# A change to a kernel

A Trainium2 kernel in raw Bass. Each change is traced through the code before it is run; then its result is given, and at the end why.

## The inputs

From the reference program:

~~~python
kernel_name = 'mk_gps_d2_gnn_r32_ae08c1'
~~~

The reference program's inputs, by name, type and shape:

~~~text
x: float32 [3125, 256]
src: int32 [50000]
dst: int32 [50000]
L0_gnn_theta_w: float32 [256, 256]
L0_gnn_theta_b: float32 [256]
L0_gnn_phi_w: float32 [256, 256]
L0_gnn_phi_b: float32 [256]
L0_mix_w_qkv: float32 [256, 768]
L0_mix_b_qkv: float32 [768]
L0_mix_norm_g: float32 [256]
L0_mix_norm_b: float32 [256]
L0_mix_w_fc1: float32 [256, 768]
L0_mix_b_fc1: float32 [768]
L0_mix_w_fc2: float32 [768, 256]
L0_mix_b_fc2: float32 [256]
L0_ffn_Wr: float32 [256, 8]
L0_ffn_br: float32 [8]
L0_ffn_W1: float32 [8, 256, 256]
L0_ffn_b1: float32 [8, 256]
L0_ffn_g1: float32 [8, 256]
L0_ffn_be1: float32 [8, 256]
L0_ffn_m1: float32 [8, 256]
L0_ffn_v1: float32 [8, 256]
L0_ffn_W2: float32 [8, 256, 256]
L0_ffn_b2: float32 [8, 256]
L0_ffn_g2: float32 [8, 256]
L0_ffn_be2: float32 [8, 256]
L0_ffn_m2: float32 [8, 256]
L0_ffn_v2: float32 [8, 256]
L0_ffn_Wo: float32 [8, 256, 256]
L0_ffn_bo: float32 [8, 256]
L1_gnn_W1l: float32 [256, 256]
L1_gnn_b1l: float32 [256]
L1_gnn_W1r: float32 [256, 256]
L1_gnn_W2l: float32 [256, 256]
L1_gnn_b2l: float32 [256]
L1_gnn_W2r: float32 [256, 256]
L1_gnn_W3l: float32 [256, 256]
L1_gnn_b3l: float32 [256]
L1_gnn_W3r: float32 [256, 256]
L1_mix_t: float32 [4]
L1_mix_w_qkv: float32 [256, 384]
L1_mix_mem_kv: float32 [2, 4, 32, 4]
L1_mix_w_out: float32 [128, 256]
L1_mix_b_out: float32 [256]
L1_mix_g_out: float32 [256]
L1_mix_g_pre: float32 [256]
L1_ffn_attention_mask: float32 [8, 1, 1, 128]
L1_ffn_wr: float32 [256, 1]
L1_ffn_br: float32 [1]
L1_ffn_w1: float32 [256, 1024]
L1_ffn_b1: float32 [1024]
L1_ffn_w2: float32 [1024, 256]
L1_ffn_b2: float32 [256]
~~~

## The kernel

This version passes the check below. Parts that the changes do not touch are left out, as marked.

~~~python
from contextlib import ExitStack
import concourse.bass as bass
from concourse import mybir
F32 = mybir.dt.float32
F16 = mybir.dt.float16
BF16 = mybir.dt.bfloat16
I32 = mybir.dt.int32
ALU = mybir.AluOpType
ACT = mybir.ActivationFunctionType
AX = mybir.AxisListType
N = 3125
E = 50000
D = 256
P = 128
KH = D // P
B = 125
NB = N // B
T = 448
NT = -(-N // T)
NP = NT * T
EC = E // B
WS = 64.0
WC = 4
# ... lines 24 to 29 stand in the diff
NEXP = 8
HID1 = 4 * D
TOPK = int(0.5 * N) - 1
BIG = 3.3895313892515355e38
ROUND = 12582912.0
class Steps:
    def __init__(self, eng, sem):
        self.eng, self.sem, self.base, self.n = eng, sem, 0, 0
    def __call__(self, ins):
        self.n += 1
        ins.then_inc(self.sem, 1)
        self.eng.wait_ge(self.sem, self.base + self.n)
    def turn(self, t, per_turn):
        self.base, self.n = t * per_turn, 0
# ... lines 44 to 47 left out
    def sb(self, name, shape, dt=F32):
        return self.enter_context(self.nc.sbuf_tensor(f"{self.stage}_{name}", shape, dt))
    def sem(self, name):
        self.sems.append(self.nc.alloc_semaphore(f"{self.stage}_{name}"))
        return self.sems[-1]
# ... lines 53 to 56 left out
        return super().__exit__(*error)
def constants(nc, c):
# ... lines 59 to 65 stand in the diff
            @block.gpsimd
            def _(pool):
                nc.gpsimd.iota(row_i[:], [[1, P]], base=0, channel_multiplier=0).then_inc(made, 1)
                nc.gpsimd.iota(col_i[:], [[0, 1]], base=0, channel_multiplier=1).then_inc(made, 1)
                nc.gpsimd.iota(c.spare[:], [[B, WC]], base=N * NP, channel_multiplier=1).then_inc(made, 1)
# ... lines 71 to 88 left out
def cols(t, width=T):
    return bass.ds(t * width, width)
def half(h):
    return slice(h * P, (h + 1) * P)
def edges_and_nodes(nc, c, src, dst, x, dram, w, loads):
    A = EC // 100
# ... lines 95 to 104 stand in the diff
        lo = s.sb("lo", [B, EC])
        free = c.a.rearrange("p k n -> p (k n)")
        oh_hi = free[0:B, 0:EC * NB // 2].bitcast(BF16).rearrange("p (e n) -> p e n", n=NB)
        free = free[:, EC * NB // 2:]
# ... lines 109 to 111 left out
        deg = s.sb("deg", [B, NB])
        tot = s.sb("tot", [B, NB])
        off = s.sb("off", [B, NB])
        last = s.sb("last", [B, NB])
# ... lines 116 to 129 left out
        mx = s.sb("mx", [P, KH])
        sm = s.sb("sm", [P, KH])
# ... lines 132 to 138 stand in the diff
        hot_used = s.sem("onehot_used")
        deg_ready = s.sem("deg_ready")
# ... lines 141 to 144 left out
        stored = s.sem("edges_stored")
# ... lines 146 to 149 left out
        view = lambda a: a.rearrange("(a c p) -> c a p", c=100, p=B)
# ... lines 151 to 154 left out
        turned, taken = s.sem("turned"), s.sem("taken")
# ... lines 156 to 162 left out
        assert NH == NB
        with nc.Block() as block:
            @block.sync
            def _(sp):
# ... lines 167 to 189 stand in the diff
                pool.wait_ge(z_ready, 1)
                for j in range(NB):
                    nc.gpsimd.dma_start(dram.adj[B * j:B * (j + 1), :], zero[:]).then_inc(zeroed, 16)
                nc.gpsimd.dma_start(dram.adj[N:N + 1, :], zero[0:1, :]).then_inc(zeroed, 16)
                pool.wait_ge(zeroed, 16 * (NB + 1))
            @block.scalar
            def _(act):
                act.wait_ge(var_ready, 1)
                nc.scalar.activation(sd[:], mv[:, :, 1], ACT.Sqrt, bias=c.eps5[0:B, 0:1]).then_inc(sd_ready, 1)
                for g, n in groups:
                    for k, (out, h) in enumerate(((c.xT, 0), (c.xT, 1), (c.yn, 0), (c.yn, 1))):
                        act.wait_ge(turned, 4 * g + k + 1)
                        nc.scalar.copy(out[:, h, 4 * B * g:4 * B * g + n * B], ps[k][:, 0:n * B]).then_inc(taken, 1)
                for j in range(NB):
                    act.wait_ge(b_done, j + 1)
                    nc.scalar.copy(xt[:, j, :], ps[j % 4][0:B, 0:D]).then_inc(b_out, 1)
                act.wait_ge(att_v, 2)
                nc.scalar.activation(att[:], gs[:], ACT.Exp).then_inc(att_a, 1)
            @block.vector
# ... lines 209 to 228 stand in the diff
                step(ins)
                for j in range(NB):
# ... lines 231 to 239 stand in the diff
                step(v.reciprocal(rs[:], sd[:]))
                for j in range(NB):
                    v.tensor_scalar(xn[:, j, 0:D], xt[:, j, :], mv[:, j, 0:1], rs[:, j:j + 1],
                                    ALU.subtract, ALU.mult).then_inc(xn_ready, 1)
                dve.wait_ge(w.loaded, w.total)
                v.tensor_tensor(wb[:], w.phi[:], w.theta[:], ALU.subtract).then_inc(wb_ready, 1)
# ... lines 246 to 249 left out
                for g in range(NH):
# ... lines 251 to 256 left out
                    v.tensor_tensor(oh_lo[:, g % 2], lo[:, g * HOT:(g + 1) * HOT].unsqueeze(2).to_broadcast([B, HOT, B]),
                                    c.row_b[:].unsqueeze(1).to_broadcast([B, HOT, B]), ALU.is_equal).then_inc(hot_ready, 1)
                dve.wait_ge(hot_used, NH)
                step(v.tensor_copy(deg[:], ps[7][0:B, 0:NB]))
# ... lines 261 to 267 stand in the diff
                v.tensor_copy(gram[:, 1, P:D + 1], ps[5][:, P:D + 1]).then_inc(gram_out, 1)
# ... lines 269 to 274 left out
                step(v.tensor_tensor_scan(off[:], tot[:], tot[:], 0.0, ALU.add, ALU.max))
                step(v.tensor_tensor(off[:], off[:], tot[:], ALU.subtract))
# ... lines 277 to 283 stand in the diff
                v.tensor_copy(rr[:], ps[2][0:1, 0:D]).then_inc(att_v, 1)
# ... lines 285 to 309 left out
            @block.tensor
# ... lines 311 to 320 stand in the diff
                    for k, (a, h) in enumerate(((xt, 0), (xt, 1), (xn, 0), (xn, 1))):
# ... lines 322 to 325 left out
                        ins.then_inc(turned, 1)
                pe.wait_ge(taken, 4 * G4)
                pe.wait_ge(wb_ready, 1)
                for j in range(NB):
# ... lines 330 to 338 left out
                    pe.wait_ge(hot_ready, j + 1)
# ... lines 340 to 345 left out
                mm(ps[7][0:B, P:P + NB], c.ones[0:B, 0:B], deg[:], start=True, stop=True).then_inc(cum, 1)
                pe.wait_ge(rd, 1)
                nc.tensor.transpose(ps[7][0:NB, 2 * P:2 * P + B], rdeg[:], c.ident[0:B, 0:B]).then_inc(rdt, 1)
                pe.wait_ge(gram_out, 1)
                nc.tensor.transpose(ps[6][:, D:D + P], gram[:, 0, P:D], c.ident[:])
# ... lines 351 to 356 stand in the diff
                    for k in range(KH):
                        mm(ps[h][:, 0:D], gram[:, k, half(h)], w.qkv[:, k, 2 * D:3 * D], start=(k == 0), stop=False)
                    mm(ps[h][:, 0:D], csum[0:1, half(h)], w.bqkv_row[0:1, 2 * D:3 * D], start=False, stop=True)
                for k in range(KH):
                    mm(ps[2][0:1, 0:D], gram[:, k, D:D + 1], w.qkv[:, k, 2 * D:3 * D], start=(k == 0), stop=False)
                mm(ps[2][0:1, 0:D], cnt[0:1, 0:1], w.bqkv_row[0:1, 2 * D:3 * D], start=False, stop=True).then_inc(att_pe, 1)
                pe.wait_ge(att_v, 1)
                for h in range(KH):
                    for k in range(KH):
                        mm(ps[3 + h][:, 0:D], w.qkv[:, k, D + h * P:D + (h + 1) * P], uu[:, k, :], start=(k == 0), stop=False)
                    ins = mm(ps[3 + h][:, 0:D], w.bqkv_row[0:1, D + h * P:D + (h + 1) * P], rr[0:1, :], start=False, stop=True)
                ins.then_inc(att_pe, 1)
                pe.wait_ge(att_v, 3)
                for h in range(KH):
# ... lines 371 to 386 stand in the diff
        dup = s.sb("dup", [B, WC * EARLY])
        q = s.sb("q", [P, KH, T])
        sx = s.sb("sx", [P, KH, T])
        cen = s.sb("cen", [P, KH, T])
        sd = s.sb("sd", [P, T])
# ... lines 392 to 460 stand in the diff
                        for h in range(KH):
                            ins = product(nc, ps[6 + h][:, 0:T], [w.qkv[:, i, half(h)] for i in range(KH)], tile)
                        ins.then_inc(pe_done, 1)
                    elif k == 1:
                        pe_wait(act_done, ACT_N, 1)
                        for h in range(KH):
                            ins = product(nc, ps[6 + h][:, 0:T], [w.theta[:, i, half(h)] for i in range(KH)], tile)
                        ins.then_inc(pe_done, 1)
                    elif k == 2:
                        pe_wait(own, DVE_N, 3)
                        for h in range(KH):
                            ins = product(nc, ps[6 + h][:, 0:T], [c.attT[:, h, :]], [q[:, h, :]])
                        ins.then_inc(pe_done, 1)
                    elif k == 3:
                        pe_wait(own, DVE_N, 5)
                        product(nc, ps[6][:, 0:T], [c.mean_w[:]] * KH, [sx[:, i, :] for i in range(KH)]).then_inc(pe_done, 1)
                    elif k == 4:
                        pe_wait(act_done, ACT_N, 2)
                        product(nc, ps[7][:, 0:T], [c.mean_w[:]] * KH, [hid[:, i, :] for i in range(KH)]).then_inc(pe_done, 1)
                    elif 6 <= k < 6 + M1:
                        m = k - 6
                        if m == 0:
                            pe_wait(own, DVE_N, 12)
                        if m >= 2:
                            pe_wait(act_done, ACT_N, 3 + m - 1)
                        product(nc, ps[6 + m % 2][:, 0:T], [w.fc1[:, i, m * P:(m + 1) * P] for i in range(KH)],
                                [hn[:, i, :] for i in range(KH)]).then_inc(pe_done, 1)
                    elif k >= 6 + M1:
                        h = k - 6 - M1
# ... lines 490 to 514 stand in the diff
                        for h in range(KH):
                            ins = a(q[:, h, :], ps[6 + h][:, 0:T], ACT.Identity, bias=w.bq[:, h:h + 1])
                        ins.then_inc(act_done, 1)
                    elif k == 3:
                        act.wait_ge(own, t * DVE_N + 7)
                        a(hid[:, 0:KH, :], cen[:], ACT.Square).then_inc(act_done, 1)
                    elif k == 4:
                        act.wait_ge(pe_done, t * PE_N + 5)
                        a(sd[:], ps[7][:, 0:T], ACT.Sqrt, bias=c.eps5[:, 0:1]).then_inc(act_done, 1)
                    elif 6 <= k < 6 + M1:
# ... lines 525 to 562 stand in the diff
                            step(v.tensor_tensor(cen[:, h, :], sx[:, h, :], ps[6][:, 0:T], ALU.subtract))
                    elif k == 5:
                        dve.wait_ge(act_done, t * ACT_N + 3)
                        step(v.reciprocal(sd[:], sd[:]))
                        for h in range(KH):
                            step(v.tensor_tensor(cen[:, h, :], cen[:, h, :], sd[:], ALU.mult))
# ... lines 569 to 599 stand in the diff
                               ALU.is_equal, ALU.mult, accum_out=c.cnt[:, at]).then_inc(counted, 1)
# ... lines 601 to 609 left out
def add_cells(nc, c, dram, pool, first, last, made=None):
    for n in range(first, last):
        if made and n >= EARLY and (n - EARLY) % NEXP == 0:
            pool.wait_ge(made, (n - EARLY) // NEXP + 1)
        if n:
            pool.wait_ge(c.added, 16 * WC * n)
        for j in range(WC):
            k = WC * n + j
            nc.gpsimd.indirect_dma_start(dram.adj_flat, bass.IndirectOffsetOnAxis(ap=c.cell_idx[:, k:k + 1], axis=0),
                                         c.cell_val[:, k:k + 1], None, compute_op=ALU.add).then_inc(c.added, 16)
    if last == NW:
        pool.wait_ge(c.added, 16 * WC * NW)
def join_max(nc, c, dram, w, plan, parts):
# ... lines 623 to 628 stand in the diff
        G4 = -(-NB // 4)
        bn_sd, high = s.sem("bn_sd"), s.sem("high")
        with nc.Block() as block:
# ... lines 632 to 637 stand in the diff
            def _(act):
# ... lines 639 to 644 left out
            def _(pool):
                for j in range(NB):
                    nc.gpsimd.indirect_dma_start(m[:, j, :], None, dram.runs[:, :],
                                                 bass.IndirectOffsetOnAxis(ap=c.last_idx[:, j:j + 1], axis=0)).then_inc(got[j], 16)
                add_cells(nc, c, dram, pool, 0, 2)
            @block.vector
            def _(dve):
# ... lines 652 to 657 stand in the diff
                    step(v.reciprocal(sv, sv))
                    step(v.tensor_tensor(w.scale[:, i], g, sv, ALU.mult))
                    step(v.tensor_tensor(b, b, m_, ALU.subtract))
                    step(v.tensor_tensor(b, b, w.scale[:, i], ALU.mult))
                    step(v.tensor_tensor(w.shift[:, i], b, be, ALU.add))
                    step(v.tensor_scalar(w.scale[:, i], w.scale[:, i], 1.0 / WS, None, ALU.mult))
                v.tensor_scalar(w.bo[:], w.bo[:], WS, None, ALU.mult)
                for g in range(G4 + 1):
# ... lines 666 to 672 stand in the diff
                            split_low(nc, dve, parts, high, range(i, i + 1))
                    if g >= 1:
                        f = g - 1
                        n = min(4, NB - 4 * f) * B
                        at = slice(4 * B * f, 4 * B * f + n)
# ... lines 678 to 697 stand in the diff
    terms = [z for (ah, al), (bh, bl) in zip(lhs, rhs) for z in ((ah, bh), (ah, bl), (al, bh))]
    for i, (a, b) in enumerate(terms):
        ins = nc.tensor.matmul(out, a, b, start=(start and i == 0), stop=(stop and i == n - 1))
    return ins
def split_high(nc, act, parts, high):
    for src, hi, lo, loaded, total in parts:
        act.wait_ge(loaded, total)
        nc.scalar.activation(hi, src, ACT.Copy, scale=WS).then_inc(high, 1)
def split_low(nc, dve, parts, high, which=None):
    for n in (range(len(parts)) if which is None else which):
        src, hi, lo, _, _ = parts[n]
# ... lines 709 to 722 left out
        ins = nc.tensor.matmul(out, a, b, start=(k == 0), stop=(k == len(lhs) - 1))
    return ins
def norm(nc, c, n, beside=None, loads=()):
    G4 = -(-NB // WC)
    with Scope(nc, f"norm{n}") as s:
        sq = s.sb("sq", [P, 2, KH, WE])
        sd, rs = s.sb("sd", [B, 2, WC]), s.sb("rs", [B, 2, WC])
        ps, out = c.ps, c.yn
        mean_done, var_done, spread = s.sem("mean_done"), s.sem("var_done"), s.sem("spread")
# ... lines 732 to 734 left out
        at = lambda g: slice(WE * g, WE * g + size(g) * B)
# ... lines 736 to 811 left out
def gate(nc, c, w, dram, parts, beside):
    with Scope(nc, "gate") as s:
# ... lines 814 to 816 left out
        ps = c.ps
# ... lines 818 to 820 left out
        turned, copied, stored = s.sem("wg_turned"), s.sem("wg_copied"), s.sem("wg_stored")
# ... lines 822 to 871 left out
def experts(nc, c, w, dram, made, beside):
    assert NT * NEXP == NW - EARLY
    with Scope(nc, "experts") as s:
# ... lines 875 to 877 left out
        krow = s.sb("krow", [B, 2, WE])
        junk = s.sb("junk", [B, 2, WE], F16)
        cell, dup = s.sb("cell", [B, WC * NEXP]), s.sb("dup", [B, WC * NEXP])
        krow_in = [s.sem(f"krow_in{b}") for b in range(2)]
        counted, own_c = s.sem("counted"), s.sem("cell_steps")
# ... lines 883 to 885 left out
        ps = c.ps
# ... lines 887 to 892 left out
        with nc.Block() as block:
# ... lines 894 to 896 left out
            def _(sp):
                def keys(n, b):
                    at = bass.ds(WE * EARLY + n * WE, WE)
                    sp.dma_start(krow[:, b, :], dram.keys[at].partition_broadcast(B)).then_inc(krow_in[b], 16)
# ... lines 901 to 914 left out
            def back(t, e, lag):
                return not (isinstance(t, int) and t == 0 and e < lag), (e - lag) % K, K * t + e - lag
            @block.tensor
            def _(pe):
# ... lines 919 to 932 left out
                def last(t, e, n):
# ... lines 934 to 1033 left out
def mix1(nc, c, w, qT, ctx, beside=None):
    with Scope(nc, "mix1") as s:
# ... lines 1036 to 1048 left out
        ps = c.ps
        at = lambda t: slice(t * T, (t + 1) * T)
# ... lines 1051 to 1053 left out
        rs_ready, spread = s.sem("rs_ready"), s.sem("spread")
# ... lines 1055 to 1062 left out
        with nc.Block() as block:
# ... lines 1064 to 1153 left out
            def _(pe):
                mm = nc.tensor.matmul
# ... lines 1156 to 1214 left out
def sage(nc, c, w, dram, layer, mix=None):
    SG = 5
    JG = NB // SG
    MPE, MACT, MDVE = 3, 2, 10
    with Scope(nc, f"sage{layer}") as s:
# ... lines 1220 to 1224 left out
        ps = c.ps
# ... lines 1226 to 1233 left out
        DVE_N = 6
        with nc.Block() as block:
            @block.sync
            def _(sp):
                def load(t, g):
                    rows = dram.adj[B * JG * g:B * JG * (g + 1), cols(t)]
# ... lines 1240 to 1247 left out
            def _(pe):
                mm = nc.tensor.matmul
# ... lines 1250 to 1350 left out
def ffn1(nc, c, w, dram, out):
    M1 = HID1 // P
    with Scope(nc, "ffn1") as s:
# ... lines 1354 to 1357 left out
        junk = s.sb("junk", [B, 2, N], BF16)
# ... lines 1359 to 1366 left out
        ps = c.ps
# ... lines 1368 to 1370 left out
        turned, copied = s.sem("o_turned"), [s.sem(f"o_copied{k}") for k in range(2)]
        stored = [s.sem(f"o_stored{k}") for k in range(8)]
        at = lambda t: slice(t * T, (t + 1) * T)
        with nc.Block() as block:
# ... lines 1375 to 1469 left out
            def _(dve):
# ... lines 1471 to 1502 left out
                for t in range(NT):
                    dve.wait_ge(y_out, KH * t + KH + 1)
                    step(v.tensor_tensor(y[:, :, at(t)], y[:, :, at(t)], sel[:, at(t)].unsqueeze(1).to_broadcast([P, KH, T]), ALU.mult))
                    v.tensor_tensor(c.xT[:, :, at(t)], c.xT[:, :, at(t)], y[:, :, at(t)], ALU.add).then_inc(fin, 1)
                for j in range(1, NB, 2):
                    dve.wait_ge(turned, j + 1)
                    if j >= 8:
                        dve.wait_ge(stored[j % 8], 16 * (j // 8))
                    v.tensor_copy(ob[:, j % 8, :], ps[j % 8][0:B, 0:D]).then_inc(copied[1], 1)
# ... lines 1512 to 1515 left out
def build(nc, i, out):
    dram = Names()
    internal = lambda name, shape, dt=F32: nc.dram_tensor(name, shape, dt, kind="Internal").ap()
# ... lines 1519 to 1527 stand in the diff
    with Scope(nc, "all") as s:
        c = Names()
        c.ps = [s.enter_context(nc.psum_tensor(f"bank{b}", [P, 512], F32)) for b in range(8)]
        c.spare = s.sb("spare", [P, WC], I32)
# ... lines 1532 to 1534 left out
        c.ident = s.sb("ident", [P, P])
        c.upto = s.sb("upto", [P, P])
        c.before = s.sb("before", [B, 2 * WE - B], F16)
# ... lines 1538 to 1542 left out
        c.ones = s.sb("ones", [P, P])
        c.mean_w = s.sb("mean_w", [P, P])
        c.eps5 = s.sb("eps5", [P, 1])
        c.eps3 = s.sb("eps3", [P, 1])
# ... lines 1547 to 1553 stand in the diff
        c.a = s.sb("a", [P, KH, NP])
        c.attT = s.sb("attT", [P, KH, P])
        constants(nc, c)
# ... lines 1557 to 1562 stand in the diff
            w.tb, w.pb, w.bq, w.ng, w.nb, w.b2 = (g.sb(n, [P, KH]) for n in ("tb", "pb", "bq", "ng", "nb", "b2"))
            w.b1 = g.sb("b1", [P, HID0 // P])
            loads = [
# ... lines 1566 to 1631 left out
def kernel(**a):
# ... lines 1633 to 1636 left out
    col = lambda v: v.reshape(-1, P).T
# ... lines 1638 to 1663 left out
~~~

## The check

Each version is built for the chip and then run in the instruction-level simulator with its race detector on. The run must end, and the outputs must be finite and agree with the reference within bounds. A version can fail by a data race, a semaphore race, a deadlock, NaN or inf, wrong values, a read of memory that it has not written, or a refusal by the build. The simulator fills memory that was never written with NaN and refuses most reads of bytes that still belong to an earlier tile.

## Change 1, to the kernel above

~~~diff
--- before.py
+++ after.py
@@ -24,6 +24,9 @@
 WE = WC * B
 NW = EC // WC
 EARLY = 44
+L = E // B
+RING, WB = 32, 8
+NONE = B
 HEADS0, HD0 = 4, 64
 HEADS1, HD1, MEM = 4, 32, 4
 HID0 = 3 * D
@@ -59,7 +62,7 @@
     with Scope(nc, "constants") as s:
         row_i = s.sb("row_i", [P, P], I32)
         col_i = s.sb("col_i", [P, 1], I32)
-        col_f = s.sb("col_f", [P, 1])
+        col_f = c.col
         made = s.sem("iota_made")
         own = s.sem("const_steps")
         with nc.Block() as block:
@@ -95,10 +98,12 @@
     with Scope(nc, "start") as s:
         src_r = s.sb("src_r", [100, A, B], I32)
         dst_r = s.sb("dst_r", [100, A, B], I32)
-        prev_r = s.sb("prev_r", [100, A, B], I32)
         f_r = s.sb("f_r", [100, 3, A, B])
-        same = prev_r[:].bitcast(F32)
-        reset = s.sb("reset", [100, A, B], BF16)
+        dst_p = s.sb("dst_p", [B, L], I32)
+        ends = s.sb("ends", [1, 2, B], I32)
+        rst_row = s.sb("rst_row", [1, 2, B])
+        part = s.sb("part", [B, 2, NB])
+        carry_t = s.sb("carry_t", [NB, B])
         dst_c = s.sb("dst_c", [B, EC])
         hi = s.sb("hi", [B, EC])
         hi_r = s.sb("hi_r", [B, EC])
@@ -132,7 +137,8 @@
         att = s.sb("att", [P, KH, P])
         ps = c.ps
         edges_in = s.sem("edges_loaded")
-        prev0 = s.sem("prev_cleared")
+        keep_in, rst_ready, rst_done = s.sem("keep_loaded"), s.sem("carry_reset_ready"), s.sem("carry_reset_spread")
+        no_carry, part_ready, part_turned, part_out = s.sem("no_carry_ready"), s.sem("carry_row_ready"), s.sem("carry_row_turned"), s.sem("carry_row_out")
         rows_ready = s.sem("rows_ready")
         cols_turned, cols_out = s.sem("cols_turned"), s.sem("cols_out")
         hot_ready = s.sem("onehot_ready")
@@ -167,23 +173,27 @@
                 with nc.allow_non_contiguous_dma(reason="rows of 500 bytes, blocks of 128 rows of weights"):
                     sp.dma_start(src_r[:], view(src)).then_inc(edges_in, 16)
                     sp.dma_start(dst_r[:], view(dst)).then_inc(edges_in, 16)
-                    sp.wait_ge(prev0, 1)
-                    sp.dma_start(prev_r[0:1, 0, 1:B], dst[0:B - 1].rearrange("(o p) -> o p", o=1)).then_inc(edges_in, 16)
-                    sp.dma_start(prev_r[1:100, 0, :], dst[B - 1:B - 1 + 99 * B].rearrange("(c p) -> c p", p=B)).then_inc(edges_in, 16)
-                    sp.dma_start(prev_r[:, 1:A, :], dst[100 * B - 1:E - 1].rearrange("(a c p) -> c a p", c=100, p=B)).then_inc(edges_in, 16)
+                    runs_of = lambda a: a.rearrange("(p k) -> p k", k=L)
+                    sp.dma_start(c.src_idx[:], runs_of(src)).then_inc(keep_in, 16)
+                    sp.dma_start(dst_p[:], runs_of(dst)).then_inc(keep_in, 16)
+                    for n, k in enumerate((0, L - 1)):
+                        sp.dma_start(ends[0:1, n, :], runs_of(dst)[:, k:k + 1].rearrange("p k -> k p")).then_inc(keep_in, 16)
                     sp.dma_start(xt[:], x.rearrange("(j p) f -> p j f", p=B)).then_inc(x_in, 16)
                     for to, from_ in loads:
                         sp.dma_start(to, from_).then_inc(w.loaded, 16)
-                    sp.wait_ge(rows_ready, 2)
+                    sp.wait_ge(rows_ready, 1)
                     sp.dma_start(view(dram.keys), f_r[:, 2]).then_inc(stored, 16)
-                    sp.dma_start(view(dram.reset), reset[:]).then_inc(stored, 16)
+                    sp.wait_ge(no_carry, 1)
+                    sp.dma_start(dram.runs[E:E + 1, :], c.carry[NONE:NONE + 1, :]).then_inc(stored, 16)
                     for j in range(NB):
                         sp.wait_ge(b_out, j + 1)
                         sp.dma_start(dram.rows[B * j:B * (j + 1), :], xt[:, j, :]).then_inc(b_stored, 16)
                     sp.wait_ge(rdo, 1)
                     sp.dma_start(dram.rdeg[0:N].rearrange("(a p) -> a p", p=B), rdeg_t[:]).then_inc(stored, 16)
                     sp.dma_start(dram.rdeg[N:NP].rearrange("(o p) -> o p", o=1), c.ones[0:1, 0:NP - N]).then_inc(stored, 16)
-                    sp.wait_ge(stored, 64)
+                    sp.wait_ge(part_out, 1)
+                    sp.dma_start(dram.carry.rearrange("(a p) -> a p", p=B), carry_t[:]).then_inc(stored, 16)
+                    sp.wait_ge(stored, 80)
                     sp.wait_ge(b_stored, 16 * NB)
             @block.gpsimd
             def _(pool):
@@ -209,20 +219,28 @@
             def _(dve):
                 step = Steps(dve, own)
                 v = nc.vector
-                v.memset(prev_r[:], -1).then_inc(prev0, 1)
+                v.memset(c.carry[:], -BIG).then_inc(no_carry, 1)
                 v.memset(zero[:], 0.0).then_inc(z_ready, 1)
                 v.memset(c.xT[:, :, N:NP], 0.0)
                 v.memset(c.yn[:, :, N:NP], 0.0)
                 v.memset(cnt[:], float(N))
                 step(v.memset(xn[:, :, D:D + 1], 1.0))
-                dve.wait_ge(edges_in, 80)
+                dve.wait_ge(edges_in, 32)
                 v.tensor_copy(f_r[:, 0], src_r[:])
                 step(v.tensor_copy(f_r[:, 1], dst_r[:]))
                 step(v.scalar_tensor_tensor(f_r[:, 2], f_r[:, 0], float(NP), f_r[:, 1], ALU.mult, ALU.add))
                 dve.sem_inc(rows_ready, 1)
-                step(v.tensor_tensor(same[:], dst_r[:], prev_r[:], ALU.is_equal))
-                step(v.tensor_scalar(same[:], same[:], 2.0, 1.0, ALU.mult, ALU.subtract))
-                v.tensor_scalar(reset[:], same[:], BIG, None, ALU.mult).then_inc(rows_ready, 1)
+                dve.wait_ge(keep_in, 64)
+                v.memset(w.keep[:, 0:1], 0.0)
+                v.memset(rst_row[0:1, 0, 0:1], 0.0)
+                v.tensor_tensor(w.keep[:, 1:L], dst_p[:, 1:L], dst_p[:, 0:L - 1], ALU.is_equal)
+                v.tensor_tensor(rst_row[0:1, 1, :], ends[0:1, 0, :], ends[0:1, 1, :], ALU.is_equal)
+                step(v.tensor_tensor(rst_row[0:1, 0, 1:B], ends[0:1, 0, 1:B], ends[0:1, 1, 0:B - 1], ALU.is_equal))
+                step(v.tensor_scalar(w.keep[:], w.keep[:], 2.0, 1.0, ALU.mult, ALU.subtract))
+                v.tensor_scalar(w.keep[:], w.keep[:], BIG, None, ALU.mult)
+                step(v.tensor_tensor(rst_row[0:1, 0, :], rst_row[0:1, 0, :], rst_row[0:1, 1, :], ALU.mult))
+                step(v.tensor_scalar(rst_row[0:1, 0, :], rst_row[0:1, 0, :], 2.0, 1.0, ALU.mult, ALU.subtract))
+                v.tensor_scalar(rst_row[0:1, 0, :], rst_row[0:1, 0, :], BIG, None, ALU.mult).then_inc(rst_ready, 1)
                 dve.wait_ge(x_in, 16)
                 for j in range(NB):
                     ins = v.bn_stats(stats[:, j, :], xt[:, j, :])
@@ -231,9 +249,10 @@
                     ins = v.bn_aggr(mv[:, j, :], stats[:, j, :])
                 ins.then_inc(var_ready, 1)
                 dve.wait_ge(cols_turned, 1)
-                v.tensor_copy(c.src_idx[:], ps[0][0:B, 0:EC])
                 v.tensor_copy(c.key_c[:], ps[2][0:B, 0:EC])
                 step(v.tensor_copy(dst_c[:], ps[1][0:B, 0:EC]))
+                dve.wait_ge(rst_done, 1)
+                step(v.tensor_copy(w.reset[:], ps[3][:, 0:B]))
                 dve.sem_inc(cols_out, 1)
                 dve.wait_ge(sd_ready, 1)
                 dve.wait_ge(var_ready, 1)
@@ -261,7 +280,6 @@
                 v.tensor_scalar(c.has[:], deg[:], 0.0, None, ALU.is_gt)
                 v.tensor_scalar(rdeg[:], deg[:], 1.0, None, ALU.max).then_inc(deg_ready, 1)
                 dve.wait_ge(deg_ready, 1)
-                step(v.tensor_scalar(c.lack[:], c.has[:], 1.0, BIG, ALU.subtract, ALU.mult))
                 v.reciprocal(rdeg[:], rdeg[:]).then_inc(rd, 1)
                 dve.wait_ge(gram_done, 1)
                 v.tensor_copy(gram[:, 0, :], ps[4][:, 0:D + 1])
@@ -277,7 +295,19 @@
                 step(v.tensor_tensor(last[:], off[:], ps[7][0:B, 0:NB], ALU.add))
                 v.tensor_copy(rdeg_t[:], ps[7][0:NB, 2 * P:2 * P + B]).then_inc(rdo, 1)
                 step(v.tensor_scalar(last[:], last[:], 1.0, 0.0, ALU.subtract, ALU.max))
+                step(v.tensor_scalar(part[:, 0], last[:], (L - 1) / 2.0, 1.0 / L, ALU.subtract, ALU.mult))
+                step(v.tensor_scalar(part[:, 0], part[:, 0], ROUND, None, ALU.add))
+                step(v.tensor_scalar(part[:, 0], part[:, 0], ROUND, None, ALU.subtract))
+                step(v.tensor_tensor(off[:], last[:], deg[:], ALU.subtract))
+                step(v.scalar_tensor_tensor(part[:, 1], part[:, 0], float(L), off[:], ALU.mult, ALU.subtract))
+                step(v.tensor_scalar(part[:, 1], part[:, 1], 1.0, None, ALU.is_gt))
+                step(v.scalar_tensor_tensor(part[:, 0], part[:, 0], float(NONE + 1), part[:, 1], ALU.subtract, ALU.mult))
+                v.tensor_scalar(part[:, 0], part[:, 0], float(NONE), None, ALU.add).then_inc(part_ready, 1)
+                step(v.scalar_tensor_tensor(last[:], last[:], float(E), c.has[:], ALU.subtract, ALU.mult))
+                step(v.tensor_scalar(last[:], last[:], float(E), None, ALU.add))
                 step(v.tensor_copy(c.last_idx[:], last[:]))
+                dve.wait_ge(part_turned, 1)
+                v.tensor_copy(carry_t[:], ps[7][0:NB, 3 * P:3 * P + B]).then_inc(part_out, 1)
                 dve.wait_ge(att_pe, 1)
                 v.tensor_copy(uu[:, 0, :], ps[0][:, 0:D])
                 v.tensor_copy(uu[:, 1, :], ps[1][:, 0:D])
@@ -311,10 +341,12 @@
             def _(pe):
                 mm = nc.tensor.matmul
                 pe.wait_ge(rows_ready, 1)
-                for k in range(3):
+                for k in (1, 2):
                     for a in range(A):
                         ins = nc.tensor.transpose(ps[k][0:B, 100 * a:100 * (a + 1)], f_r[:, k, a, :], c.ident[0:100, 0:100])
                 ins.then_inc(cols_turned, 1)
+                pe.wait_ge(rst_ready, 1)
+                mm(ps[3][:, 0:B], c.ones[0:1, :], rst_row[0:1, 0, :], start=True, stop=True).then_inc(rst_done, 1)
                 pe.wait_ge(cols_out, 1)
                 for g, n in groups:
                     pe.wait_ge(xn_ready, 4 * g + n)
@@ -351,6 +383,8 @@
                 for h in range(KH):
                     ins = nc.tensor.transpose(ps[6][0:1, half(h)], gram[:, h, D:D + 1], c.ident[:])
                 ins.then_inc(gram_done, 1)
+                pe.wait_ge(part_ready, 1)
+                nc.tensor.transpose(ps[7][0:NB, 3 * P:3 * P + B], part[:, 0], c.ident[0:B, 0:B]).then_inc(part_turned, 1)
                 pe.wait_ge(gram_out, 2)
                 pe.wait_ge(b_out, NB)
                 for h in range(KH):
@@ -371,16 +405,13 @@
                     ins = nc.tensor.transpose(ps[h][:, 0:P], att[:, h, :], c.ident[:])
                 ins.then_inc(att_pe, 1)
 def edges_and_mix0(nc, c, dram, w):
-    SLOTS = NW // NT
-    SETS = SLOTS // 2
-    COUNTS = (0, 1, 7, 9, 11, 12)
-    assert SLOTS == 14 and len(COUNTS) * NT + 2 == EARLY and N * NP + WE < 1 << 24
+    COUNTS = WC * EARLY
+    AT = [57 * t + 4 * k + 1 for t in range(NT) for k in range(14)]
+    assert N * NP + WE < 1 << 24 and L == EC and E == B * L and L % WB == 0 and RING % WB == 0
     M1 = HID0 // P
+    NBAT, BATS = L // WB, RING // WB
     with Scope(nc, "mix0") as s:
-        got = [s.sb(f"got{i}", [B, D]) for i in range(SETS * WC)]
-        rst = s.sb("rst", [P, 2, WE], BF16)
-        scan = s.sb("scan", [P, 2, KH, WE])
-        back = s.sb("back", [B, 2, WC, D])
+        ring = s.sb("ring", [B, RING, D])
         krow = s.sb("krow", [B, 2, WE])
         junk = s.sb("junk", [B, 2, WE], F16)
         cell = s.sb("cell", [B, WC * EARLY])
@@ -392,69 +423,47 @@
         hn = s.sb("hn", [P, KH, T])
         hid = s.sb("hid", [P, M1, T])
         ab = s.sb("ab", [P, KH])
+        full = s.sb("full", [P, KH, B])
         ps = c.ps
-        gathered = [s.sem(f"gathered{i}") for i in range(SETS * WC)]
-        rst_in = [s.sem(f"rst_in{b}") for b in range(2)]
+        gathered = [s.sem(f"gathered{i}") for i in range(RING)]
         krow_in = [s.sem(f"krow_in{b}") for b in range(2)]
-        stored = [s.sem(f"run_stored{b}") for b in range(2)]
-        turned, scanned, turned_back, copied = s.sem("turned"), s.sem("scanned"), s.sem("turned_back"), s.sem("copied")
+        stored = [s.sem(f"run_stored{b}") for b in range(BATS)]
+        scanned, ends_turned, ends_scanned, ends_back = s.sem("scanned"), s.sem("ends_turned"), s.sem("ends_scanned"), s.sem("ends_back")
         counted, own_c = s.sem("counted"), s.sem("count_steps")
         pe_done, act_done, own = s.sem("mix_pe"), s.sem("mix_act"), s.sem("mix_steps")
         PE_N, ACT_N, DVE_N = 7 + M1, 3 + M1, 14
-        runs = dram.runs.rearrange("(w c p) f -> w p c f", c=WC, p=B)
+        runs = dram.runs[0:E, :].rearrange("(p k) f -> p k f", k=L)
+        at = lambda t: slice(t * T, (t + 1) * T)
         with nc.Block() as block:
             @block.gpsimd
             def _(pool):
-                for n in range(NW):
-                    for j in range(WC):
-                        if n >= SETS:
-                            pool.wait_ge(turned, WC * (n - SETS) + j + 1)
-                        i, k = WC * (n % SETS) + j, WC * n + j
-                        nc.gpsimd.indirect_dma_start(got[i][:, :], None, dram.rows[:, :],
-                                                     bass.IndirectOffsetOnAxis(ap=c.src_idx[:, k:k + 1], axis=0)).then_inc(gathered[i], 16)
+                for k in range(L):
+                    if k >= RING and k % WB == 0:
+                        n = (k - RING) // WB
+                        pool.wait_ge(stored[n % BATS], 16 * (n // BATS + 1))
+                        pool.wait_ge(scanned, WB * (n + 1) + 2)
+                    nc.gpsimd.indirect_dma_start(ring[:, k % RING, :], None, dram.rows[:, :],
+                                                 bass.IndirectOffsetOnAxis(ap=c.src_idx[:, k:k + 1], axis=0)).then_inc(gathered[k % RING], 16)
             @block.sync
             def _(sp):
-                def store(n, b):
-                    sp.wait_ge(copied, 2 * n + 4)
-                    sp.dma_start(runs[bass.ds(n, 1)].rearrange("o p c f -> (o p) c f"), back[:, b]).then_inc(stored[b], 16)
-                for b in range(2):
-                    sp.sem_inc(stored[b], 16)
-                    sp.wait_ge(scanned, 2)
-                    sp.dma_start(rst[:, b, :], dram.reset[b * WE:(b + 1) * WE].partition_broadcast(P)).then_inc(rst_in[b], 16)
-                    sp.dma_start(krow[:, b, :], dram.keys[b * WE:(b + 1) * WE].partition_broadcast(B)).then_inc(krow_in[b], 16)
-                with sp.Fori(0, NT) as t:
-                    for k in range(SLOTS):
-                        n, b = SLOTS * t + k, k % 2
-                        store(n, b)
-                        sp.dma_start(rst[:, b, :], dram.reset[bass.ds((n + 2) * WE, WE)].partition_broadcast(P)).then_inc(rst_in[b], 16)
-                        if k - 1 in COUNTS:
-                            r = COUNTS.index(k - 1)
-                            q = len(COUNTS) * t + r + 2
-                            sp.dma_start(krow[:, r % 2, :], dram.keys[bass.ds(q * WE, WE)].partition_broadcast(B)).then_inc(krow_in[r % 2], 16)
-                for b in range(2):
-                    store(NW - 2 + b, b)
-                for b in range(2):
-                    sp.wait_ge(stored[b], 16 * (NW // 2 + 1))
+                def keys(n):
+                    sp.dma_start(krow[:, n % 2, :], dram.keys[n * WE:(n + 1) * WE].partition_broadcast(B)).then_inc(krow_in[n % 2], 16)
+                keys(0)
+                keys(1)
+                asked = 2
+                for n in range(NBAT):
+                    sp.wait_ge(scanned, WB * (n + 1) + 1)
+                    sp.dma_start(runs[:, WB * n:WB * (n + 1), :], ring[:, WB * (n % BATS):WB * (n % BATS + 1), :]).then_inc(stored[n % BATS], 16)
+                    while asked < EARLY and COUNTS * WB * (n + 1) // L >= WC * (asked - 1):
+                        sp.wait_ge(counted, WC * (asked - 1) + 2)
+                        keys(asked)
+                        asked += 1
+                for b in range(BATS):
+                    sp.wait_ge(stored[b], 16 * len(range(b, NBAT, BATS)))
             @block.tensor
             def _(pe):
-                def forward(n, b, i, loads):
-                    pe.wait_ge(scanned, 2 * n + 2)
-                    for j in range(WC):
-                        pe.wait_ge(gathered[WC * i + j], 16 * loads)
-                        for h in range(KH):
-                            ins = nc.tensor.transpose(ps[2 * b + h][:, B * j:B * (j + 1)], got[WC * i + j][:, half(h)], c.ident[0:B, 0:B])
-                        ins.then_inc(turned, 1)
-                def backward(n, b):
-                    pe.wait_ge(scanned, 2 * n + 6)
-                    pe.wait_ge(copied, 2 * n + 2)
-                    for j in range(WC):
-                        for h in range(KH):
-                            at = D * (j % 2) + P * h
-                            ins = nc.tensor.transpose(ps[4 + j // 2][0:B, at:at + P], scan[:, b, h, B * j:B * (j + 1)], c.ident[:])
-                        if j % 2:
-                            ins.then_inc(turned_back, 1)
                 def piece(t, k):
-                    tile = [c.yn[:, i, cols(t)] for i in range(KH)]
+                    tile = [c.yn[:, i, at(t)] for i in range(KH)]
                     pe_wait = lambda sem, per, n: pe.wait_ge(sem, t * per + n)
                     if k == 0:
                         pe_wait(own, DVE_N, 1)
@@ -490,25 +499,20 @@
                         pe_wait(act_done, ACT_N, 3 + M1)
                         product(nc, ps[6 + h][:, 0:T], [w.fc2[:, m, half(h)] for m in range(M1)],
                                 [hid[:, m, :] for m in range(M1)]).then_inc(pe_done, 1)
-                pe.sem_inc(turned_back, 4)
-                forward(0, 0, 0, 1)
-                with pe.Fori(0, NT) as t:
-                    for k in range(SLOTS):
-                        forward(SLOTS * t + k + 1, (k + 1) % 2, (k + 1) % SETS, 2 * t + (k + 1) // SETS + 1)
+                for t in range(NT):
+                    for k in range(14):
                         piece(t, k)
-                        backward(SLOTS * t + k, k % 2)
-                for n in range(SLOTS * NT, NW):
-                    if n + 1 < NW:
-                        forward(n + 1, (n + 1) % 2, (n + 1) % SETS, (n + 1) // SETS + 1)
-                    backward(n, n % 2)
+                pe.wait_ge(scanned, L + 1)
+                for h in range(KH):
+                    ins = nc.tensor.transpose(ps[h][:, 0:B], ring[:, (L - 1) % RING, half(h)], c.ident[0:B, 0:B])
+                ins.then_inc(ends_turned, 1)
+                pe.wait_ge(ends_scanned, KH)
+                for h in range(KH):
+                    ins = nc.tensor.transpose(ps[2][0:B, half(h)], full[:, h, :], c.ident[:])
+                ins.then_inc(ends_back, 1)
             @block.scalar
             def _(act):
                 a = nc.scalar.activation
-                def copy(n, b):
-                    act.wait_ge(stored[b], 8 * (n - b) + 16)
-                    for i in range(2):
-                        act.wait_ge(turned_back, 2 * n + 5 + i)
-                        nc.scalar.copy(back[:, b, 2 * i:2 * i + 2, :], ps[4 + i][0:B, 0:2 * D]).then_inc(copied, 1)
                 def piece(t, k):
                     if k == 0:
                         act.wait_ge(pe_done, t * PE_N + 1)
@@ -525,38 +529,33 @@
                         m = k - 6
                         act.wait_ge(pe_done, t * PE_N + 6 + m)
                         a(hid[:, m, :], ps[6 + m % 2][:, 0:T], ACT.Gelu, bias=w.b1[:, m:m + 1]).then_inc(act_done, 1)
-                act.sem_inc(copied, 2)
-                with act.Fori(0, NT) as t:
-                    for k in range(SLOTS):
+                for t in range(NT):
+                    for k in range(14):
                         piece(t, k)
-                        copy(SLOTS * t + k, k % 2)
-                for n in range(SLOTS * NT, NW):
-                    copy(n, n % 2)
+                act.wait_ge(ends_back, 1)
+                nc.scalar.copy(c.carry[0:B, :], ps[2][0:B, 0:D])
             @block.vector
             def _(dve):
                 v = nc.vector
                 step = Steps(dve, own)
-                def scans(n, b):
-                    dve.wait_ge(rst_in[b], 8 * (n - b) + 16)
-                    dve.wait_ge(turned, WC * n + WC)
-                    dve.wait_ge(turned_back, 2 * n + 2)
-                    for h in range(KH):
-                        dve.wait_ge(scanned, 2 * n + 3 + h)
-                        v.tensor_tensor_scan(scan[:, b, h, :], rst[:, b, :], ps[2 * b + h][:, 0:WE],
-                                             scan[:, 1 - b, h, WE - 1:WE], ALU.min, ALU.max).then_inc(scanned, 1)
-                def count(n, b):
-                    dve.wait_ge(krow_in[b], 8 * (n - b) + 16)
-                    count_equals(v, dve, c, n, WC * n, krow[:, b, :], junk, counted)
+                def scan(k):
+                    dve.wait_ge(gathered[k % RING], 16 * (k // RING + 1))
+                    dve.wait_ge(scanned, k + 1)
+                    v.scalar_tensor_tensor(ring[:, k % RING, :], ring[:, (k - 1) % RING, :], w.keep[:, k:k + 1], ring[:, k % RING, :],
+                                           ALU.min, ALU.max).then_inc(scanned, 1)
+                def count(i):
+                    n, j = divmod(i, WC)
+                    dve.wait_ge(krow_in[n % 2], 16 * (n // 2 + 1))
+                    count_equals(v, dve, c, n, WC * n, krow[:, n % 2, :], junk, counted, range(j, j + 1))
                 def piece(t, k):
-                    at = cols(t)
                     if k == 1:
                         dve.wait_ge(pe_done, t * PE_N + 2)
                         for h in range(KH):
-                            step(v.tensor_scalar(c.a[:, h, at], ps[6 + h][:, 0:T], ab[:, h:h + 1], None, ALU.add))
+                            step(v.tensor_scalar(c.a[:, h, at(t)], ps[6 + h][:, 0:T], ab[:, h:h + 1], None, ALU.add))
                     elif k == 2:
                         dve.wait_ge(pe_done, t * PE_N + 3)
                         for h in range(KH):
-                            step(v.tensor_tensor(sx[:, h, :], ps[6 + h][:, 0:T], c.yn[:, h, at], ALU.add))
+                            step(v.tensor_tensor(sx[:, h, :], ps[6 + h][:, 0:T], c.yn[:, h, at(t)], ALU.add))
                     elif k == 3:
                         dve.wait_ge(pe_done, t * PE_N + 4)
                         for h in range(KH):
@@ -569,31 +568,30 @@
                         for h in range(KH):
                             step(v.tensor_scalar(hn[:, h, :], cen[:, h, :], w.ng[:, h:h + 1], w.nb[:, h:h + 1], ALU.mult, ALU.add))
                     elif k == 7:
-                        step(v.tensor_tensor(c.xT[:, :, at], c.xT[:, :, at], sx[:], ALU.add))
+                        step(v.tensor_tensor(c.xT[:, :, at(t)], c.xT[:, :, at(t)], sx[:], ALU.add))
                     elif k >= 6 + M1:
                         h = k - 6 - M1
                         dve.wait_ge(pe_done, t * PE_N + 6 + M1 + h)
-                        step(v.scalar_tensor_tensor(c.xT[:, h, at], ps[6 + h][:, 0:T], w.b2[:, h:h + 1], c.xT[:, h, at], ALU.add, ALU.add))
-                v.memset(scan[:, 1, :, :], -BIG).then_inc(scanned, 4)
+                        step(v.scalar_tensor_tensor(c.xT[:, h, at(t)], ps[6 + h][:, 0:T], w.b2[:, h:h + 1], c.xT[:, h, at(t)], ALU.add, ALU.add))
+                v.memset(ring[:, RING - 1, :], -BIG).then_inc(scanned, 1)
                 dve.sem_inc(counted, 2)
                 step(v.tensor_tensor(ab[:], w.tb[:], w.pb[:], ALU.add))
-                step.n = 1
-                with dve.Fori(0, NT) as t:
-                    step.turn(t, DVE_N)
-                    step.n = 1
-                    for k in range(SLOTS):
-                        scans(SLOTS * t + k, k % 2)
-                        if k in COUNTS:
-                            r = COUNTS.index(k)
-                            count(len(COUNTS) * t + r, r % 2)
-                        piece(t, k)
-                for n in range(SLOTS * NT, NW):
-                    scans(n, n % 2)
-                    count(n - NW + EARLY, n % 2)
+                for k in range(L):
+                    scan(k)
+                    for i in range(COUNTS * k // L, COUNTS * (k + 1) // L):
+                        count(i)
+                    if k in AT:
+                        t, p = divmod(AT.index(k), 14)
+                        step.turn(0, 0)
+                        step.base = 1 + DVE_N * t + (0, 0, 2, 4, 6, 6, 11, 11, 12, 12, 12, 12, 12, 13)[p]
+                        piece(t, p)
+                dve.wait_ge(ends_turned, 1)
+                for h in range(KH):
+                    v.tensor_tensor_scan(full[:, h, :], w.reset[:], ps[h][:, 0:B], -BIG, ALU.min, ALU.max).then_inc(ends_scanned, 1)
                 dve.wait_ge(counted, WC * EARLY + 2)
                 make_cells(v, Steps(dve, own_c), c, cell[:], dup[:], slice(0, WC * EARLY), EARLY)
-def count_equals(v, dve, c, n, done, krow, junk, counted):
-    for j in range(WC):
+def count_equals(v, dve, c, n, done, krow, junk, counted, which=range(WC)):
+    for j in which:
         at = bass.ds(WC * n + j, 1)
         dve.wait_ge(counted, done + j + 1)
         v.scalar_tensor_tensor(junk[:, j % 2, :], krow, c.key_c[:, at], c.before[:, WE - B * (j + 1):2 * WE - B * (j + 1)],
@@ -623,6 +621,8 @@
     w.total = 16 * sum(sem is w.loaded for _, _, sem in plan)
     with Scope(nc, "join_max") as s:
         m = s.sb("m", [B, NB, D])
+        rows, hot = c.yn[0:NONE + 1, 0, 0:N], c.yn[0:NONE + 1, 1, 0:N]
+        rows_in, hot_ready, spread = s.sem("carry_rows_in"), s.sem("carry_hot"), s.sem("carry_spread")
         t1 = s.sb("t1", [P, 2, 4 * B])
         got = [s.sem(f"m_got{i}") for i in range(NB)]
         masked, turned, summed, own = s.sem("m_masked"), s.sem("m_turned"), s.sem("m_summed"), s.sem("join_steps")
@@ -632,6 +632,7 @@
             @block.sync
             def _(sp):
                 with nc.allow_non_contiguous_dma(reason="weights in blocks of 128 rows"):
+                    sp.dma_start(rows, dram.carry.partition_broadcast(NONE + 1)).then_inc(rows_in, 16)
                     for to, from_, sem in plan:
                         sp.dma_start(to, from_).then_inc(sem, 16)
             @block.scalar
@@ -652,6 +653,8 @@
                 v = nc.vector
                 step = Steps(dve, own)
                 step(v.memset(c.eps3[:], 1e-3))
+                dve.wait_ge(rows_in, 16)
+                v.tensor_scalar(hot, rows, c.col[0:NONE + 1, 0:1], None, ALU.is_equal).then_inc(hot_ready, 1)
                 dve.wait_ge(bn_sd, 2)
                 for i in range(2):
                     b, g, be, m_, sv = (w.bn[:, i, k] for k in range(5))
@@ -666,7 +669,8 @@
                     if g < G4:
                         for j in range(4 * g, min(4 * g + 4, NB)):
                             dve.wait_ge(got[j], 16)
-                            v.tensor_scalar(m[:, j, :], m[:, j, :], c.has[:, j:j + 1], c.lack[:, j:j + 1], ALU.mult, ALU.add).then_inc(masked, 1)
+                            dve.wait_ge(spread, j + 1)
+                            v.tensor_tensor(m[:, j, :], m[:, j, :], c.ps[6 + j % 2][0:B, 0:D], ALU.max).then_inc(masked, 1)
                     if g >= G4 - len(parts):
                         i = g - (G4 - len(parts))
                         if i < len(parts):
@@ -678,20 +682,29 @@
                         for h in range(KH):
                             k = 2 * f + h
                             dve.wait_ge(turned, k + 1)
-                            v.tensor_tensor(t1[:, h, 0:n], c.ps[k % 8][:, 0:n], c.a[:, h, at], ALU.add).then_inc(summed, 1)
+                            v.tensor_tensor(t1[:, h, 0:n], c.ps[k % 6][:, 0:n], c.a[:, h, at], ALU.add).then_inc(summed, 1)
                             dve.wait_ge(summed, k + 1)
                             step(v.scalar_tensor_tensor(c.xT[:, h, at], t1[:, h, 0:n], 0.0, c.xT[:, h, at], ALU.max, ALU.add))
             @block.tensor
             def _(pe):
+                def spread_carry(j):
+                    if j >= 2:
+                        pe.wait_ge(masked, j - 1)
+                    nc.tensor.matmul(c.ps[6 + j % 2][0:B, 0:D], hot[:, B * j:B * (j + 1)], c.carry[:], start=True, stop=True).then_inc(spread, 1)
+                pe.wait_ge(hot_ready, 1)
+                for j in range(4):
+                    spread_carry(j)
                 for g in range(G4):
                     n = min(4, NB - 4 * g)
+                    for j in range(4 * g + 4, min(4 * g + 8, NB)):
+                        spread_carry(j)
                     pe.wait_ge(masked, 4 * g + n)
                     for h in range(KH):
                         k = 2 * g + h
-                        if k >= 8:
-                            pe.wait_ge(summed, k - 7)
+                        if k >= 6:
+                            pe.wait_ge(summed, k - 5)
                         for i in range(n):
-                            ins = nc.tensor.transpose(c.ps[k % 8][:, B * i:B * (i + 1)], m[:, 4 * g + i, half(h)], c.ident[0:B, 0:B])
+                            ins = nc.tensor.transpose(c.ps[k % 6][:, B * i:B * (i + 1)], m[:, 4 * g + i, half(h)], c.ident[0:B, 0:B])
                         ins.then_inc(turned, 1)
 def product3(nc, out, lhs, rhs, start=True, stop=True):
     n = 3 * len(lhs)
@@ -1519,9 +1532,9 @@
     dram.adj = internal("adjacency", (N + 1, NP), F16)
     dram.adj_flat = dram.adj.rearrange("a (b o) -> (a b) o", o=1)
     dram.rows = internal("b_rows", (N, D))
-    dram.runs = internal("run_max", (E, D))
+    dram.runs = internal("run_max", (E + 1, D))
     dram.keys = internal("edge_keys", (E,))
-    dram.reset = internal("edge_resets", (E,), BF16)
+    dram.carry = internal("carry_of", (N,))
     dram.rdeg = internal("degree_inverse", (NP,))
     dram.gate = internal("gate_rows", (NEXP, NP))
     dram.sel = internal("selected", (N,))
@@ -1547,7 +1560,8 @@
         c.src_idx = s.sb("src_idx", [B, EC], I32)
         c.key_c = s.sb("key_c", [B, EC])
         c.has = s.sb("has", [B, NB])
-        c.lack = s.sb("lack", [B, NB])
+        c.col = s.sb("col", [P, 1])
+        c.carry = s.sb("carry", [NONE + 1, D])
         c.last_idx = s.sb("last_idx", [B, NB], I32)
         c.xT = s.sb("xT", [P, KH, NP])
         c.yn = s.sb("yn", [P, KH, NP])
@@ -1557,6 +1571,7 @@
         with Scope(nc, "w0") as g:
             w = Names()
             w.loaded = g.sem("w0_loaded")
+            w.keep, w.reset = g.sb("keep", [B, L]), g.sb("reset", [P, B])
             w.theta, w.phi = g.sb("theta", [P, KH, D]), g.sb("phi", [P, KH, D])
             w.qkv, w.fc1, w.fc2 = g.sb("qkv", [P, KH, 3 * D]), g.sb("fc1", [P, KH, HID0]), g.sb("fc2", [P, HID0 // P, D])
             w.bqkv_row = g.sb("bqkv_row", [1, 3 * D])
~~~

### Trace

1. Hunks in order.
   - Header: adds `L`=400, `RING`=32, `WB`=8, `NONE`=125.
   - `constants`: `col_f` becomes `c.col`.
   - `start` buffers: `prev_r` and `reset` go; `dst_p`, `ends`, `rst_row`, `part`, `carry_t` and new semaphores come.
   - `start` sync: loads `c.src_idx`, `dst_p`, `ends` on `keep_in`; stores row E of `dram.runs` and `dram.carry`; `stored` total becomes 80.
   - `start` vector: builds `w.keep`, `rst_row`, `w.reset` (via `ps[3]`), `part`, `carry_t`.
   - `start` tensor: transposes only k=1,2, a spread matmul into `ps[3]`, a transpose into `ps[7]` columns 384 to 508.
   - `edges_and_mix0`: 28 `got` tiles, `rst`, `scan`, `back` go; one `ring` [125, 32, 256] comes, with in-place running maxima, stores in batches of 8 and a carry scan at the end.
   - `count_equals`: gains `which`.
   - `join_max`: one-hot matmul of `c.carry` into banks 6 and 7; transposes rotate over 6 banks.
   - `build`: `dram.runs` has E+1 rows; `c.col`, `c.carry`, `w.keep`, `w.reset` are added and `c.lack` removed.

2. Is `c.col` written before its readers? `constants(nc, c)` follows its allocation and fills what was `col_f`; `join_max` reads partitions 0 to 125 of a [128,1] tile. The filling lines are left out but only the name changes.

3. `stored` in `start`: keys, row E, two `rdeg` stores and `dram.carry` make five DMAs, 5*16 = 80, the new wait. `keep_in`: `src_idx`, `dst_p` and two `ends` loads make 64, which matches `dve.wait_ge(keep_in, 64)`. `edges_in` now has two DMAs, 32. `rows_ready` gets one increment, and sync and tensor both wait for 1. All totals are full sums, so none can be met by a partial count.

4. Could tensor and vector block each other in `start`? Tensor transposes, then waits `rst_ready`. Vector increments `rst_ready` before it waits for `cols_turned`, then `rst_done`, then raises `cols_out`. Later, tensor raises `gram_done` and waits `part_ready`; vector reaches `part_ready` after `ps[7]` reads that depend on earlier tensor work, then waits `part_turned`, which comes right after. `att_pe` follows in both. No cycle is visible.
   The `ps[7]` region ends at column 509 of 512, inside the bank, and vector's previous reads of that bank precede `part_ready`.

5. Values of `keep`: equality 1 or 0 becomes +1 or -1, then ±BIG; min with -BIG discards the running value. Column 0 is -BIG in every partition, so each partition starts afresh, and the cross-partition part is handled by `rst_row` and `full`. Empty nodes get index (last-E)*0+E = E, the -BIG row. The arithmetic is consistent.

6. The ring, steady state. Scan k waits `gathered[k % 32] >= 16*(k//32+1)` and `scanned >= k+1`; the memset makes `scanned` 1, scan 0 makes it 2, scan k makes it k+2. The store of batch n waits `8(n+1)+1`, meaning scan 8n+7 is complete. For k=32, n=0, the gather waits `stored[0] >= 16` and `scanned >= 10`, meaning scan 8 has finished reading slot 7. For k=200, n=21: `stored[1] >= 96`, `scanned >= 178`; scan 176 has finished reading slot 175%32=15. Last batch, k=392, n=45: `stored[1] >= 192`, `scanned >= 370`. Reuse from k=32 on is ordered against both the store and the neighbouring scan.

7. The ring, first trip. Before the loop, vector runs `v.memset(ring[:, RING - 1, :], -BIG).then_inc(scanned, 1)`, a write to slot 31. Scan 0 takes `ring[:, (k - 1) % RING, :]`, with k=0 slot -1 % 32 = 31, a read of slot 31. Who else touches slot 31? The pool gather k=31 writes `ring[:, 31, :]`.
   Question: what holds gather 31 behind the memset and scan 0? The pool's only waits are under `if k >= RING and k % WB == 0`. For k = 0 to 31 that condition is false, so gathers 0 to 31 are issued with no wait at all. The first pool wait comes at k=32, after gather 31 has been issued.

8. Could another edge supply the order? Scan 31 waits `gathered[31] >= 16`, but that orders vector after the gather, not the gather after scan 0. The end of the preceding scope precedes both queues and cannot put one after the other. DMAs are not held by vector progress: the Trainium skill's DMA page says a semaphore wait happens only on the issuing sequencer before dispatch, and this sequencer issues none. So the memset of slot 31 and the DMA write of slot 31 are unordered, as are scan 0's read of slot 31 and that write.
   If the gather landed first, the memset would also overwrite the data for k=31. On a late gather the values would be right, since `keep[:, 0]` is -BIG, but the accesses still lack an ordering edge. This holds on every schedule.

9. Key rows: key q is requested once 4(q-1) counts are done. Key 2 is issued at n=1 after scan 15, with `counted >= 6`; count 8 first falls at k=18. The margin of four counts is about nine scans, above the batch of eight, so there is no hang. The `step.base` table matches 2+2+2+5+1+1+1 = 14.

10. Space: mix0 drops 28672+2000+8000+8192 bytes and gains 32768+1000, so it shrinks. Long-lived growth is about 3 KB per partition; the total cannot be formed from the printed lines. The new vector scan has SBUF operands starting at partition 0 and an fp32 [125,1] scalar, a legal form.

11. `join_max`: `hot_ready` precedes the first spread matmul; for j>=2, `masked >= j-1` frees the bank of j-2. The six-bank transposes wait `summed >= k-5`. Contraction uses 126 partitions on both operands. These close.

12. Forecast: the unordered writes and read of ring slot 31 at the start of `mix0` are certain for a detector that looks for ordering. No earlier build refusal, hang or semaphore fault was found. A data race is expected first.

Verdict before the run: it fails with a data race (chance of passing: 4 in 100).

### Result

The version failed with a data race.

~~~text
RaceCondition: Single-core race (core 0)
WRITE(mix0_ring) without proper synchronization with prior op READ(mix0_ring) which is DVE instruction #197, but this WRITE is only synchronized with DVE instructions through #194. The current op is SDMA packets on SWDGE queue 0 (qPoolDynamic) engines 11,12,13,14,15 (#57 on engine 0).
Prior Instruction I-3338 : DVE TensorScalarPtr wait:S[mix0_scanned]>=1 out=[dt.float32@mix0_ring_set:[[8192, 125], [1, 256]]] in=[dt.float32@mix0_ring_set+7936:[[8192, 125], [1, 256]], dt.float32@w0_keep_set:[[400, 125], [1, 1]], dt.float32@mix0_ring_set:[[8192, 125], [1, 256]]] op0=AluOpType.min reverse0=False op1=AluOpType.max reverse1=False apply_transpose=False is_tensor_scalar_addr=False is_scalar_tensor_tensor=True is_tensor_tensor_scan=False negate_second_output=False  update:S[mix0_scanned]++1
Current Instruction I-1446 :  PL DMACopy out=[dt.float32@mix0_ring_set+7936:[[8192, 125], [1, 256]]] in=[dt.float32@b_rows_set:[[256, 3125], [1, 256]], dt.int32@all_src_idx_set+31:[[400, 125], [1, 1]], R[Pool_last_index_1444]] queue=qPoolDynamic mode=Copy oob_is_err=True cce_op=AluOpType.bypass single_packet=False ant_dge_precooked=False  update:S[mix0_gathered31]+=16
~~~

## Trying a fix

Steps 7 and 8 found this fault. Offset 7936 is 31*256, slot 31; I-3338 is scan 0, DVE #197, and I-1446 is gather 31, synchronized only through #194. The gather must wait for `scanned` at 2, which covers both the memset and scan 0.

~~~diff
--- before.py
+++ after.py
@@ -443,4 +443,6 @@
                         pool.wait_ge(stored[n % BATS], 16 * (n // BATS + 1))
                         pool.wait_ge(scanned, WB * (n + 1) + 2)
+                    elif k == RING - 1:
+                        pool.wait_ge(scanned, 2)
                     nc.gpsimd.indirect_dma_start(ring[:, k % RING, :], None, dram.rows[:, :],
                                                  bass.IndirectOffsetOnAxis(ap=c.src_idx[:, k:k + 1], axis=0)).then_inc(gathered[k % RING], 16)
~~~

`scanned` reaches 2 only when the memset and scan 0 are complete, so gather 31 follows both. Scan 0 needs only gather 0, issued earlier, so no cycle arises, and each later scan's increment follows the counted ones. No count or space total changes. The remaining risk is a second fault hidden behind this one, in `join_max` or in left-out lines; the printed waits there close. Chance of passing: 84 in 100.

The patched version passed the check.

The passing run confirms that the named race is gone, in the simulator only; the patched version was not run on a chip. The patch cures the fault: `pool.wait_ge(scanned, 2)` puts gather 31 behind both the memset and scan 0. It gives up the overlap of that gather with scan 0. A seed tile outside `ring` would be another place to mend. No new fault showed in `join_max`.

## Why change 1 failed

The rule comes from the message: a DMA write must be synchronized with a compute engine's earlier read of its bytes. Before the change the seed stood in `scan[:, 1, :, :]`, which no gather wrote, and each `got` tile was gathered into again only after a wait on `turned`.

On a chip the named read is harmless by value: `w.keep[:, 0:1]` becomes -BIG, so any finite row gives -BIG. A memset landing after gather 31 would destroy that row. Nothing excludes this, but it needs 32 gathers to outrun one early memset (not run).

The trace in hindsight. The forecast was right. Step 7 decided it by running k = 0 and finding no Pool wait before k = 32; step 8 looked for another edge and found none. The message confirms the read and write of slot 31; it does not name the memset that step 8 also lists.

Step 9 is false in "count 8 first falls at k=18". The range for k = 18 is 176*18//400 = 7 to 176*19//400 = 8, which is count 7. Count 8 falls at k = 20, where 176*21//400 = 9. The conclusion of no hang there survives.

Step 2 rests on left-out lines for the filling of `c.col`. The pass of the patched version settles the open points of steps 2 and 4 for the simulator only.

To carry over. When separate tiles are merged into one ring whose first step reads slot (k - 1) % RING, check the slot that k = 0 wraps to against the first-trip producers, which a guard such as `k >= RING` leaves without a wait.
